# A change to a kernel

A Trainium2 kernel in raw Bass. Each change is traced through the code before it is run; then its result is given, and at the end why.

## The inputs

The reference program's inputs, by name, type and shape:

~~~text
r_dense_features: float32 [2048, 128]
ids: int32 [2048, 26]
tbl_0: float32 [1000, 128]
tbl_1: float32 [1000, 128]
tbl_2: float32 [1000, 128]
tbl_3: float32 [1000, 128]
tbl_4: float32 [1250, 128]
tbl_5: float32 [1250, 128]
tbl_6: float32 [125000, 128]
tbl_7: float32 [1000, 128]
tbl_8: float32 [1000, 128]
tbl_9: float32 [1000, 128]
tbl_10: float32 [1250, 128]
tbl_11: float32 [12500, 128]
tbl_12: float32 [1000, 128]
tbl_13: float32 [1000, 128]
tbl_14: float32 [1250, 128]
tbl_15: float32 [12500, 128]
tbl_16: float32 [1250, 128]
tbl_17: float32 [1000, 128]
tbl_18: float32 [1250, 128]
tbl_19: float32 [1000, 128]
tbl_20: float32 [1250, 128]
tbl_21: float32 [12500, 128]
tbl_22: float32 [1250, 128]
tbl_23: float32 [1000, 128]
tbl_24: float32 [1000, 128]
tbl_25: float32 [12500, 128]
W_top1: float32 [607, 512]
b_top1: float32 [512]
W_top2: float32 [512, 256]
b_top2: float32 [256]
W_top3: float32 [256, 1]
~~~

## The kernel

This version passes the check below.

~~~python
import concourse.bass as bass
from concourse import mybir
from contextlib import ExitStack
P = 128
D = 128
BATCH = 2048
TURNS = 8
SPAN = 2 * P
TABLES = 26
VECTORS = TABLES + 1
LOOKUP_TABLES = [0, 1, 2, 3, 7, 8, 9, 12, 13, 17]
LOOKUPS = len(LOOKUP_TABLES)
BLOCKS = 8
HOTS = 3
COUPLES = -(-LOOKUPS // 2)
BANK_LOADS = [len(range(n, COUPLES, 2)) for n in range(2)]
GATHER_TABLES = [t for t in range(TABLES) if t not in LOOKUP_TABLES]
GATHERS = len(GATHER_TABLES)
SLOT_VECTOR = [0] + [1 + t for t in GATHER_TABLES + LOOKUP_TABLES]
PACK = 4
PACKS = -(-GATHERS // PACK)
QUADS = 4
ROWS = P // QUADS
GROUP = ROWS // 2
HEIGHT = [2, 5, 8, 11, 14, 18, 20, 24, 26]
TRIPLES = len(HEIGHT)
OFFSET = [sum(HEIGHT[:t]) for t in range(TRIPLES)]
assert sum(HEIGHT) == P
COLS = 3
TERMS = COLS + 1
HIDDEN1, HIDDEN2 = 512, 256
CHUNKS1, CHUNKS2 = HIDDEN1 // P, HIDDEN2 // P
STEPS = CHUNKS1 + CHUNKS2 + 1
MID = LOOKUPS - 3
GSB_ITEMS, W1_ITEMS = 3, 4
ITEMS = LOOKUPS + TERMS
def build(nc, dense_t, gather_ids, lookup_ids, gather_tables, lookup_tables, w_terms, b1, w2, b2, w3, out):
    fp32, f32r, i32 = mybir.dt.float32, mybir.dt.float32r, mybir.dt.int32
    ACT = mybir.ActivationFunctionType
    ALU = mybir.AluOpType
    with ExitStack() as ctx:
        def sbuf(name, shape, dtype=fp32, stack=ctx):
            return stack.enter_context(nc.sbuf_tensor(name, shape, dtype))
        def psum(name, shape):
            return ctx.enter_context(nc.psum_tensor(name, shape, fp32))
        def sem(name):
            return ctx.enter_context(nc.semaphore(name))
        with ExitStack() as early:
            stage = sbuf("stage", [P, LOOKUPS - GSB_ITEMS, BLOCKS * D], stack=early)
        w1_high = sbuf("w1_high", [P, TERMS, HIDDEN1], f32r)
        w1_low = sbuf("w1_low", [P, TERMS, HIDDEN1], f32r)
        terms_high = sbuf("terms_high", [P, 2, TERMS, P], f32r)
        terms_low = sbuf("terms_low", [P, 2, TERMS, P], f32r)
        h1 = sbuf("h1", [P, CHUNKS1, SPAN])
        h2 = sbuf("h2", [P, CHUNKS2, SPAN])
        gsb = sbuf("gsb", [P, VECTORS, P])
        idx = sbuf("idx", [P, 2 * TURNS, GATHERS], i32)
        ids = [sbuf(f"ids{n}", [P, 2, SPAN], i32) for n in range(2)]
        rows = [sbuf(f"rows{b}", [P, GATHERS, D]) for b in range(2)]
        vecT = sbuf("vecT", [P, SPAN, VECTORS])
        terms = sbuf("terms", [P, 2, TERMS, P])
        y = sbuf("y", [1, SPAN])
        w2s = sbuf("w2s", [P, CHUNKS1, HIDDEN2])
        w3s = sbuf("w3s", [P, CHUNKS2])
        b1s = sbuf("b1s", [P, CHUNKS1])
        b2s = sbuf("b2s", [P, CHUNKS2])
        ident = sbuf("ident", [P, P])
        table_high = [sbuf(f"table_high{t}", [P, BLOCKS, D], f32r) for t in range(LOOKUPS)]
        table_low = [sbuf(f"table_low{t}", [P, BLOCKS, D], f32r) for t in range(LOOKUPS)]
        onehot = [sbuf(f"onehot{n}", [P, BLOCKS, SPAN], f32r) for n in range(HOTS)]
        row_number = sbuf("row_number", [P, BLOCKS])
        psI = [psum(f"psI{n}", [P, 2, SPAN]) for n in range(2)]
        psT = [psum(f"psT{n}", [P, 512]) for n in range(2)]
        psG = psum("psG", [P, 2, 512])
        psM = [psum(f"psM{n}", [P, 512]) for n in range(2)]
        idx_in = sem("idx_in")
        ids_in = [sem(f"ids_in{n}") for n in range(2)]
        dense_in = sem("dense_in")
        gathered = [[sem(f"gathered{b}_{k}") for k in range(PACKS)] for b in range(2)]
        constants_in = sem("constants_in")
        item_in = [sem(f"item_in{n}") for n in range(ITEMS)]
        ident_zeroed = sem("ident_zeroed")
        ident_ready = sem("ident_ready")
        row_number_ready = sem("row_number_ready")
        w_dense_ready = sem("w_dense_ready")
        item_high = sem("item_high")
        item_low = sem("item_low")
        ids_spread = [sem(f"ids_spread{n}") for n in range(2)]
        onehot_ready = sem("onehot_ready")
        looked_up = sem("looked_up")
        lookup_moved = sem("lookup_moved")
        dense_moved = sem("dense_moved")
        pack_ready = sem("pack_ready")
        scalar_packs = sem("scalar_packs")
        vector_packs = sem("vector_packs")
        gram_ready = sem("gram_ready")
        scalar_gram = sem("scalar_gram")
        vector_gram = sem("vector_gram")
        spread_in = [sem(f"spread_in{b}") for b in range(2)]
        high_ready = sem("high_ready")
        low_ready = sem("low_ready")
        mlp_ready = sem("mlp_ready")
        mlp_moved = sem("mlp_moved")
        y_stored = sem("y_stored")
        SPREAD = 16 * TRIPLES
        SP_TRIPLES = 5
        block = ctx.enter_context(nc.Block())
        def pack_slots(k):
            return min(PACK, GATHERS - k * PACK)
        V_PACKS = [[], list(range(1, PACKS, 2))]
        S_PACKS = [[k for k in range(PACKS) if k not in V_PACKS[b]] for b in range(2)]
        def pack_moved(turn, b, k):
            if k in V_PACKS[b]:
                each = [len(v) for v in V_PACKS]
                return vector_packs, turn * sum(each) + b * each[0] + V_PACKS[b].index(k) + 1
            each = [len(s) for s in S_PACKS]
            return scalar_packs, turn * sum(each) + b * each[0] + S_PACKS[b].index(k) + 1
        def pack_bank(b, k):
            return psT[k % 2] if b else psG[:, k % 2, :]
        stage_end = stage[:, W1_ITEMS:, :].rearrange("p t n -> p (t n)")
        gsb_flat = gsb[:, :, :].rearrange("p v s -> p (v s)")
        def item(n):
            flat = "p k d -> p (k d)"
            if n < LOOKUPS:
                raw = gsb_flat[:, n * 1024:(n + 1) * 1024] if n < GSB_ITEMS else stage[:, n - GSB_ITEMS, :]
                return raw, table_high[n][:, :, :].rearrange(flat), table_low[n][:, :, :].rearrange(flat)
            j = n - LOOKUPS
            return stage_end[:, j * HIDDEN1:(j + 1) * HIDDEN1], w1_high[:, j, :], w1_low[:, j, :]
        w_again = stage_end[:, TERMS * HIDDEN1:(TERMS + 1) * HIDDEN1]
        def load_table(queue, n):
            queue.dma_start(item(n)[0], lookup_tables[n]).then_inc(item_in[n], 16)
        def spread_triple(queue, b, t):
            flat = "p j s -> p (j s)"
            queue.dma_start(terms[OFFSET[t]:OFFSET[t] + HEIGHT[t], b, 0:COLS, :].rearrange(flat),
                            gsb[ROWS * b:ROWS * b + HEIGHT[t], COLS * t:COLS * (t + 1), :].rearrange(flat))\
                 .then_inc(spread_in[b], 16)
        @block.sync
        def _(sp):
            def load_ids(turn, q, first=False):
                if q >= 2 or not first:
                    sp.wait_ge(ids_spread[q % 2], turn * BANK_LOADS[q % 2] + q // 2)
                n = min(2, LOOKUPS - 2 * q)
                sp.dma_start(ids[q % 2][:, 0:n, :],
                             lookup_ids[turn:turn + 1, 2 * q:2 * q + n, :].to_broadcast([P, n, SPAN]))\
                  .then_inc(ids_in[q % 2], 16)
            def load_dense(turn):
                sp.dma_start(terms[:, :, COLS, :],
                             dense_t[:, turn * SPAN:(turn + 1) * SPAN].rearrange("d (b s) -> d b s", b=2))\
                  .then_inc(dense_in, 16)
            def spread(turn, b, triples=TRIPLES):
                sp.wait_ge(scalar_gram, turn * 2 + b + 1)
                sp.wait_ge(vector_gram, turn * 2 + b + 1)
                for t in range(triples):
                    spread_triple(sp, b, t)
            load_ids(0, 0, True)
            sp.dma_start(idx[:, :, :], gather_ids).then_inc(idx_in, 16)
            load_table(sp, 0)
            load_ids(0, 1, True)
            for n in range(2, LOOKUPS):
                load_table(sp, n)
            load_ids(0, 2)
            load_dense(0)
            sp.dma_start(w2s[:, :, :], w2.rearrange("(k p) n -> p k n", p=P)).then_inc(constants_in, 16)
            sp.dma_start(w3s[:, :], w3).then_inc(constants_in, 16)
            sp.dma_start(b1s[:, :], b1).then_inc(constants_in, 16)
            sp.dma_start(b2s[:, :], b2).then_inc(constants_in, 16)
            load_ids(0, 3)
            load_ids(0, 4)
            load_ids(1, 1)
            load_ids(1, 0)
            sp.wait_ge(item_low, LOOKUPS)
            for j in range(TERMS):
                n = LOOKUPS + j
                sp.dma_start(item(n)[0], w_terms[:, j, :]).then_inc(item_in[n], 16)
            sp.dma_start(w_again, w_terms[:, TERMS, :]).then_inc(item_in[ITEMS - 1], 16)
            def ids_and_spreads(turn, more):
                if more:
                    load_ids(turn + 1, 0)
                    load_ids(turn + 1, 3)
                    load_ids(turn + 1, 2)
                spread(turn, 0)
                if more:
                    load_ids(turn + 1, 4)
                spread(turn, 1, TRIPLES if more else SP_TRIPLES)
            def one_turn(turn, more):
                if more:
                    load_ids(turn + 1, 1)
                sp.wait_ge(low_ready, turn * 2)
                load_dense(turn)
                ids_and_spreads(turn, more)
            load_ids(1, 3)
            load_ids(1, 2)
            spread(0, 0)
            load_ids(1, 4)
            spread(0, 1)
            for turn in range(1, TURNS):
                one_turn(turn, turn < TURNS - 1)
        @block.gpsimd
        def _(pool):
            pool.memset(ident[:, :], 0.0).then_inc(ident_zeroed, 1)
            pool.iota(row_number[:, :], pattern=[[1, BLOCKS]], base=0, channel_multiplier=BLOCKS,
                      allow_small_or_imprecise_dtypes=True)\
                .then_inc(row_number_ready, 1)
            pool.wait_ge(ident_zeroed, 1)
            pool.affine_select(out=ident[:, :], in_=ident[:, :], compare_op=ALU.not_equal, fill=1.0,
                               base=0, pattern=[[-1, P]], channel_multiplier=1).then_inc(ident_ready, 1)
            pool.wait_ge(idx_in, 16)
            for turn in range(TURNS):
                for b in range(2):
                    for s, table in enumerate(gather_tables):
                        k = s // PACK
                        if turn and s % PACK == 0:
                            pool.wait_ge(pack_ready, (turn - 1) * (2 * PACKS) + b * PACKS + k + 1)
                        pool.indirect_dma_start(
                            out=rows[b][:, s, :], out_offset=None, in_=table,
                            in_offset=bass.IndirectOffsetOnAxis(ap=idx[:, 2 * turn + b, s:s + 1], axis=0),
                        ).then_inc(gathered[b][k], 16)
        @block.tensor
        def _(pe):
            def look_up(turn, u, first=False):
                if u >= 2:
                    pe.wait_ge(lookup_moved, turn * LOOKUPS + u - 1)
                if first:
                    pe.wait_ge(item_low, u + 1)
                pe.wait_ge(onehot_ready, turn * LOOKUPS + u + 1)
                o = psT[u % 2][:, 0:SPAN]
                for k in range(BLOCKS):
                    hot = onehot[u % HOTS][:, k, :]
                    pe.matmul(o, table_high[u][:, k, :], hot, start=k == 0, stop=False)
                    last = pe.matmul(o, table_low[u][:, k, :], hot, start=False, stop=k == BLOCKS - 1)
                last.then_inc(looked_up, 1)
            def transpose(turn, b, k, first=False):
                pe.wait_ge(gathered[b][k], (turn + 1) * (16 * pack_slots(k)))
                if k >= 2:
                    pe.wait_ge(*pack_moved(turn, b, k - 2))
                elif b == 0 and not first:
                    pe.wait_ge(scalar_gram, turn * 2)
                    pe.wait_ge(vector_gram, turn * 2)
                for s in range(pack_slots(k)):
                    last = pe.transpose(pack_bank(b, k)[:, s * P:(s + 1) * P], rows[b][:, k * PACK + s, :], ident[:, :])
                last.then_inc(pack_ready, 1)
            def gram_ready_to_go(turn, b):
                for k in range(max(0, PACKS - 3), PACKS):
                    pe.wait_ge(*pack_moved(turn, b, k))
                if b == 0:
                    pe.wait_ge(lookup_moved, turn * LOOKUPS + LOOKUPS)
                    pe.wait_ge(dense_moved, turn + 1)
                else:
                    pe.wait_ge(scalar_gram, turn * 2 + 1)
                    pe.wait_ge(vector_gram, turn * 2 + 1)
            def gram(b):
                for h in range(2):
                    for g in range(GROUP):
                        for q in range(QUADS):
                            at = b * P + ROWS * q + GROUP * h + g
                            last = pe.matmul(psG[ROWS * q:ROWS * q + VECTORS, h, g * VECTORS:(g + 1) * VECTORS],
                                             vecT[:, at, :], vecT[:, at, :], start=True, stop=True)
                    last.then_inc(gram_ready, 1)
            def layer1(m, c):
                if c == 0:
                    pe.wait_ge(high_ready, m * 2 + 2)
                    pe.wait_ge(mlp_moved, m * STEPS)
                    pe.wait_ge(item_low, ITEMS)
                    pe.wait_ge(constants_in, 16 * 4)
                elif c >= 2:
                    pe.wait_ge(mlp_moved, m * STEPS + c - 1)
                w = slice(c * P, (c + 1) * P)
                o = psM[c % 2][:, 0:SPAN]
                for j in range(TERMS):
                    pe.matmul(o, w1_high[:, j, w], terms_high[:, :, j, :], start=j == 0, stop=False)
                    pe.matmul(o, w1_low[:, j, w], terms_high[:, :, j, :], start=False, stop=False)
                if c == 0:
                    pe.wait_ge(low_ready, m * 2 + 2)
                for j in range(TERMS):
                    last = pe.matmul(o, w1_high[:, j, w], terms_low[:, :, j, :], start=False, stop=j == TERMS - 1)
                last.then_inc(mlp_ready, 1)
            def layer2(m, c, chunks):
                pe.wait_ge(mlp_moved, m * STEPS + max(chunks[-1] + 1, CHUNKS1 - 1 + c))
                for k in chunks:
                    last = pe.matmul(psM[c % 2][:, 0:SPAN], w2s[:, k, c * P:(c + 1) * P], h1[:, k, :],
                                     start=k == 0, stop=k == CHUNKS1 - 1)
                if chunks[-1] == CHUNKS1 - 1:
                    last.then_inc(mlp_ready, 1)
            def layer3(m):
                for k in range(CHUNKS2):
                    pe.wait_ge(mlp_moved, m * STEPS + CHUNKS1 + k + 1)
                    last = pe.matmul(psM[0][0:1, 0:SPAN], w3s[:, k:k + 1], h2[:, k, :],
                                     start=k == 0, stop=k == CHUNKS2 - 1)
                last.then_inc(mlp_ready, 1)
            pe.wait_ge(ident_ready, 1)
            def lookups_and_packs(turn, first=False):
                for u in range(MID):
                    look_up(turn, u, first)
                transpose(turn, 0, 0, first)
                transpose(turn, 0, 1, first)
                look_up(turn, MID, first)
                for k in range(2, PACKS):
                    transpose(turn, 0, k)
                for u in range(MID + 1, LOOKUPS):
                    look_up(turn, u, first)
            lookups_and_packs(0, True)
            gram_ready_to_go(0, 0)
            gram(0)
            for k in range(PACKS):
                transpose(0, 1, k)
            gram_ready_to_go(0, 1)
            gram(1)
            FIRST, SECOND = range(CHUNKS1 // 2), range(CHUNKS1 // 2, CHUNKS1)
            with pe.Fori(1, TURNS) as turn:
                lookups_and_packs(turn)
                layer1(turn - 1, 0)
                gram_ready_to_go(turn, 0)
                gram(0)
                for c in range(1, CHUNKS1):
                    layer1(turn - 1, c)
                transpose(turn, 1, 0)
                transpose(turn, 1, 1)
                layer2(turn - 1, 0, FIRST)
                for k in range(2, PACKS):
                    transpose(turn, 1, k)
                layer2(turn - 1, 0, SECOND)
                layer2(turn - 1, 1, range(CHUNKS1))
                gram_ready_to_go(turn, 1)
                gram(1)
                layer3(turn - 1)
            last_turn = TURNS - 1
            for c in range(CHUNKS1):
                layer1(last_turn, c)
            pe.wait_ge(mlp_moved, last_turn * STEPS + CHUNKS1)
            for c in range(CHUNKS2):
                layer2(last_turn, c, range(CHUNKS1))
            layer3(last_turn)
        def move_gram(move, b, h, q):
            at = ROWS * q + GROUP * h
            return move(gsb[ROWS * b:ROWS * b + VECTORS, :, at:at + GROUP],
                        psG[ROWS * q:ROWS * q + VECTORS, h, 0:GROUP * VECTORS]
                        .rearrange("f (g v) -> f v g", v=VECTORS))
        def pack_places(b, k):
            n = pack_slots(k)
            return (vecT[:, b * P:(b + 1) * P, 1 + k * PACK:1 + k * PACK + n],
                    pack_bank(b, k)[:, 0:n * P].rearrange("d (s p) -> d p s", s=n))
        @block.vector
        def _(dve):
            def make_onehot(turn, u, first=False):
                n = u // 2 % 2
                dve.wait_ge(ids_spread[n], turn * BANK_LOADS[n] + u // 4 + 1)
                if u >= HOTS:
                    dve.wait_ge(looked_up, turn * LOOKUPS + u - HOTS + 1)
                elif not first:
                    dve.wait_ge(looked_up, turn * LOOKUPS - ((LOOKUPS - 1 - u) % HOTS))
                dve.tensor_tensor(onehot[u % HOTS][:, :, :],
                                  psI[n][:, u % 2, :].unsqueeze(1).to_broadcast([P, BLOCKS, SPAN]),
                                  row_number[:, :].unsqueeze(2).to_broadcast([P, BLOCKS, SPAN]),
                                  ALU.is_equal).then_inc(onehot_ready, 1)
            def pack(turn, b, k):
                dve.wait_ge(pack_ready, turn * (2 * PACKS) + b * PACKS + k + 1)
                dve.tensor_copy(*pack_places(b, k)).then_inc(vector_packs, 1)
            def gram(turn, b, first=False):
                if not first:
                    dve.wait_ge(spread_in[b], turn * SPREAD)
                for h in range(2):
                    dve.wait_ge(gram_ready, turn * 4 + 2 * b + h + 1)
                    for q in (2, 3):
                        last = move_gram(dve.tensor_copy, b, h, q)
                last.then_inc(vector_gram, 1)
            def low_item(n):
                raw, high, low = item(n)
                if n == ITEMS - 1:
                    dve.wait_ge(item_in[n], 2 * 16)
                    dve.tensor_tensor(raw, raw, w_again, ALU.add).then_inc(w_dense_ready, 1)
                dve.wait_ge(item_high, n + 1)
                dve.tensor_tensor(low, raw, high.bitcast(fp32), ALU.subtract).then_inc(item_low, 1)
            def low_terms(m, b):
                dve.wait_ge(high_ready, m * 2 + b + 1)
                dve.tensor_tensor(terms_low[:, b, :, :], terms[:, b, :, :], terms_high[:, b, :, :].bitcast(fp32),
                                  ALU.subtract).then_inc(low_ready, 1)
            dve.wait_ge(row_number_ready, 1)
            for u in range(HOTS - 1):
                make_onehot(0, u, True)
                low_item(u)
            make_onehot(0, HOTS - 1, True)
            for u in range(HOTS, LOOKUPS):
                low_item(u - 1)
                make_onehot(0, u)
            low_item(LOOKUPS - 1)
            for u in range(HOTS):
                make_onehot(1, u)
            gram(0, 0, True)
            for k in V_PACKS[1]:
                pack(0, 1, k)
            gram(0, 1, True)
            for n in range(LOOKUPS, ITEMS):
                low_item(n)
            def one_turn(turn, more):
                for u in range(HOTS, LOOKUPS - 1):
                    make_onehot(turn, u)
                low_terms(turn - 1, 0)
                low_terms(turn - 1, 1)
                make_onehot(turn, LOOKUPS - 1)
                if more:
                    for u in range(HOTS):
                        make_onehot(turn + 1, u)
                gram(turn, 0)
                for k in V_PACKS[1]:
                    pack(turn, 1, k)
                gram(turn, 1)
            with dve.Fori(1, TURNS - 1) as turn:
                one_turn(turn, True)
            one_turn(TURNS - 1, False)
            low_terms(TURNS - 1, 0)
            low_terms(TURNS - 1, 1)
        @block.scalar
        def _(act):
            def spread_ids(turn, q, first=False):
                if q >= 2:
                    act.wait_ge(onehot_ready, turn * LOOKUPS + 2 * (q - 1))
                elif not first:
                    act.wait_ge(onehot_ready, turn * LOOKUPS - 2 * ((COUPLES - 1 - q) % 2))
                n = min(2, LOOKUPS - 2 * q)
                act.wait_ge(ids_in[q % 2], turn * (16 * BANK_LOADS[q % 2]) + 16 * (q // 2 + 1))
                n = min(2, LOOKUPS - 2 * q)
                act.activation(psI[q % 2][:, 0:n, :], ids[q % 2][:, 0:n, :], ACT.Copy).then_inc(ids_spread[q % 2], 1)
            def high_item(n):
                raw, high, _ = item(n)
                if n == ITEMS - 1:
                    act.wait_ge(w_dense_ready, 1)
                else:
                    act.wait_ge(item_in[n], 16)
                if n == LOOKUPS:
                    act.wait_ge(item_low, GSB_ITEMS + W1_ITEMS)
                act.activation(high, raw, ACT.Copy).then_inc(item_high, 1)
            def move_lookup(turn, u, first=False):
                act.wait_ge(looked_up, turn * LOOKUPS + u + 1)
                if u == 0 and not first:
                    act.wait_ge(gram_ready, turn * 4)
                act.activation(vecT[:, :, 1 + GATHERS + u], psT[u % 2][:, 0:SPAN], ACT.Copy)\
                   .then_inc(lookup_moved, 1)
            def move_dense(turn):
                act.wait_ge(dense_in, turn * 16 + 16)
                act.activation(vecT[:, :, 0].rearrange("d (b s) -> d b s", b=2), terms[:, :, COLS, :], ACT.Copy)\
                   .then_inc(dense_moved, 1)
            def pack(turn, b, k):
                act.wait_ge(pack_ready, turn * (2 * PACKS) + b * PACKS + k + 1)
                act.activation(*pack_places(b, k), ACT.Copy).then_inc(scalar_packs, 1)
            def gram(turn, b, first=False):
                if not first:
                    act.wait_ge(spread_in[b], turn * SPREAD)
                for h in range(2):
                    act.wait_ge(gram_ready, turn * 4 + 2 * b + h + 1)
                    for q in (0, 1):
                        last = move_gram(lambda to, of: act.activation(to, of, ACT.Copy), b, h, q)
                last.then_inc(scalar_gram, 1)
            def high_terms(m, b):
                act.wait_ge(spread_in[b], m * SPREAD + SPREAD)
                act.activation(terms_high[:, b, :, :], terms[:, b, :, :], ACT.Copy).then_inc(high_ready, 1)
            def relu1(m, c):
                act.wait_ge(mlp_ready, m * STEPS + c + 1)
                act.activation(h1[:, c, :], psM[c % 2][:, 0:SPAN], ACT.Relu, bias=b1s[:, c:c + 1])\
                   .then_inc(mlp_moved, 1)
            def relu2(m, c):
                act.wait_ge(mlp_ready, m * STEPS + CHUNKS1 + c + 1)
                act.activation(h2[:, c, :], psM[c % 2][:, 0:SPAN], ACT.Relu, bias=b2s[:, c:c + 1])\
                   .then_inc(mlp_moved, 1)
            def store_y(m):
                act.wait_ge(mlp_ready, m * STEPS + STEPS)
                act.wait_ge(y_stored, m * 16 + 16)
                act.activation(y[:, :], psM[0][0:1, 0:SPAN], ACT.Copy).then_inc(mlp_moved, 1)
                act.wait_ge(mlp_moved, m * STEPS + STEPS)
                act.dma_start(out[:, bass.ds(m * SPAN, SPAN)], y[:, :]).then_inc(y_stored, 16)
            act.sem_inc(y_stored, 16)
            load_table(act, 1)
            spread_ids(0, 0, True)
            high_item(0)
            spread_ids(0, 1, True)
            for n in range(1, 4):
                high_item(n)
            for u in range(MID):
                move_lookup(0, u, True)
                if u % 2 == 0 and u // 2 + 2 < COUPLES:
                    spread_ids(0, u // 2 + 2)
                if 4 + u < LOOKUPS:
                    high_item(4 + u)
            pack(0, 0, 0)
            pack(0, 0, 1)
            move_lookup(0, MID, True)
            spread_ids(1, 1)
            for k in range(2, PACKS):
                pack(0, 0, k)
            for u in range(MID + 1, LOOKUPS):
                move_lookup(0, u, True)
                if u == MID + 1:
                    spread_ids(1, 0)
                    move_dense(0)
            act.wait_ge(constants_in, 16 * 4)
            act.wait_ge(item_low, GSB_ITEMS)
            gram(0, 0, True)
            for k in S_PACKS[1]:
                pack(0, 1, k)
            spread_ids(1, 2)
            gram(0, 1, True)
            for n in range(LOOKUPS, ITEMS):
                high_item(n)
            act.wait_ge(item_low, ITEMS)
            def one_turn(turn, more):
                for u in range(MID):
                    move_lookup(turn, u)
                    if u % 2 == 0 and 3 <= u // 2 + 2 < COUPLES:
                        spread_ids(turn, u // 2 + 2)
                high_terms(turn - 1, 0)
                high_terms(turn - 1, 1)
                pack(turn, 0, 0)
                pack(turn, 0, 1)
                move_lookup(turn, MID)
                if more:
                    spread_ids(turn + 1, 1)
                for k in range(2, PACKS):
                    pack(turn, 0, k)
                for u in range(MID + 1, LOOKUPS):
                    move_lookup(turn, u)
                    if u == MID + 1:
                        move_dense(turn)
                        if more:
                            spread_ids(turn + 1, 0)
                relu1(turn - 1, 0)
                gram(turn, 0)
                for c in range(1, CHUNKS1):
                    relu1(turn - 1, c)
                for k in S_PACKS[1]:
                    pack(turn, 1, k)
                if more:
                    spread_ids(turn + 1, 2)
                relu2(turn - 1, 0)
                relu2(turn - 1, 1)
                gram(turn, 1)
                store_y(turn - 1)
                if not more:
                    act.wait_ge(vector_gram, turn * 2 + 2)
                    for t in range(SP_TRIPLES, TRIPLES):
                        spread_triple(act, 1, t)
            with act.Fori(1, TURNS - 1) as turn:
                one_turn(turn, True)
            one_turn(TURNS - 1, False)
            last_turn = TURNS - 1
            high_terms(last_turn, 0)
            high_terms(last_turn, 1)
            for c in range(CHUNKS1):
                relu1(last_turn, c)
            for c in range(CHUNKS2):
                relu2(last_turn, c)
            store_y(last_turn)
            act.wait_ge(y_stored, 16 * (TURNS + 1))
def kernel(**inputs):
    import numpy as np
    import concourse.bacc as bacc
    from concourse.bass_utils import run_bass_kernel_spmd
    nc = bacc.Bacc("TRN2", target_bir_lowering=False, num_devices=1)
    arrays = {}
    def give(name, a):
        a = np.ascontiguousarray(a)
        arrays[name] = a
        return nc.dram_tensor(name, a.shape, mybir.dt.from_np(a.dtype), kind="ExternalInput").ap()
    w1 = np.asarray(inputs["W_top1"])
    row_of_pair = {}
    for f in range(VECTORS):
        for g in range(f + 1, VECTORS):
            row_of_pair[f, g] = D + len(row_of_pair)
    w_terms = np.zeros((P, TERMS + 1, HIDDEN1), w1.dtype)
    for g in range(VECTORS):
        t, j = divmod(g, COLS)
        for f in range(g):
            u, v = sorted((SLOT_VECTOR[f], SLOT_VECTOR[g]))
            w_terms[OFFSET[t] + f, j] = w1[row_of_pair[u, v]]
    w_terms[:, COLS] = w1[:D]
    w_terms[:, COLS + 1] = w1[D + len(row_of_pair):]
    ids = np.asarray(inputs["ids"])
    def on_partitions(t):
        table = np.asarray(inputs[f"tbl_{t}"])
        padded = np.zeros((P * BLOCKS, D), table.dtype)
        padded[:len(table)] = table
        return padded.reshape(P, BLOCKS * D)
    out = nc.dram_tensor("y_out", (1, BATCH), mybir.dt.float32, kind="ExternalOutput").ap()
    build(nc,
          give("dense_t", np.asarray(inputs["r_dense_features"]).T),
          give("gather_ids", ids[:, GATHER_TABLES].reshape(2 * TURNS, P, GATHERS).transpose(1, 0, 2)),
          give("lookup_ids", ids[:, LOOKUP_TABLES].reshape(TURNS, SPAN, LOOKUPS).transpose(0, 2, 1)),
          [give(f"tbl_{t}", inputs[f"tbl_{t}"]) for t in GATHER_TABLES],
          [give(f"tbl_{t}", on_partitions(t)) for t in LOOKUP_TABLES],
          give("w_terms", w_terms),
          give("b1", np.asarray(inputs["b_top1"]).reshape(CHUNKS1, P).T),
          give("w2", inputs["W_top2"]),
          give("b2", np.asarray(inputs["b_top2"]).reshape(CHUNKS2, P).T),
          give("w3", np.asarray(inputs["W_top3"]).reshape(CHUNKS2, P).T),
          out)
    r = run_bass_kernel_spmd(nc, [arrays], core_ids=[0])
    return r.results[0]["y_out"].reshape(BATCH, 1)
~~~

## The check

Each version is built for the chip and then run in the instruction-level simulator with its race detector on. The run must end, and the outputs must be finite and agree with the reference within bounds. A version can fail by a data race, a semaphore race, a deadlock, NaN or inf, wrong values, a read of memory that it has not written, or a refusal by the build. The simulator fills memory that was never written with NaN and refuses most reads of bytes that still belong to an earlier tile. The race detector takes semaphore waits and drains, with what follows from them, as order. Queue order serves between TensorE's matmuls and transposes, except in the row-tile case below; on another engine it does not order a compute instruction's write after an earlier compute instruction's read, whatever the distance. It also counts as data races, when nothing orders them, two engines on one PSUM bank and 32-partition quadrant, reads included; two matmuls from different row tiles of one tiling mode into one bank and quadrant; and two Pool instructions in which different Q7 cores both read or both write the same 16 partitions, the cores being counted from each operand's start partition. A wait on an engine's compute instruction covers its earlier compute instructions. Most reads of SBUF or PSUM bytes last written under another tensor's name are refused, padding included.

## Change 1, to the kernel above

~~~diff
--- before.py
+++ after.py
@@ -32,8 +32,10 @@
 CHUNKS1, CHUNKS2 = HIDDEN1 // P, HIDDEN2 // P
 STEPS = CHUNKS1 + CHUNKS2 + 1
 MID = LOOKUPS - 3
-GSB_ITEMS, W1_ITEMS = 3, 4
 ITEMS = LOOKUPS + TERMS
+RAW = 4
+SPLIT_ORDER = list(range(RAW, LOOKUPS)) + list(range(RAW)) + list(range(LOOKUPS, ITEMS))
+SPLIT_AT = [SPLIT_ORDER.index(n) for n in range(ITEMS)]
 def build(nc, dense_t, gather_ids, lookup_ids, gather_tables, lookup_tables, w_terms, b1, w2, b2, w3, out):
     fp32, f32r, i32 = mybir.dt.float32, mybir.dt.float32r, mybir.dt.int32
     ACT = mybir.ActivationFunctionType
@@ -45,13 +47,13 @@
             return ctx.enter_context(nc.psum_tensor(name, shape, fp32))
         def sem(name):
             return ctx.enter_context(nc.semaphore(name))
+        w1_high = sbuf("w1_high", [P, TERMS, HIDDEN1], f32r)
         with ExitStack() as early:
-            stage = sbuf("stage", [P, LOOKUPS - GSB_ITEMS, BLOCKS * D], stack=early)
-        w1_high = sbuf("w1_high", [P, TERMS, HIDDEN1], f32r)
+            raw_w = sbuf("raw_w", [P, TERMS + 1, HIDDEN1], stack=early)
         w1_low = sbuf("w1_low", [P, TERMS, HIDDEN1], f32r)
+        h1 = sbuf("h1", [P, CHUNKS1, SPAN])
         terms_high = sbuf("terms_high", [P, 2, TERMS, P], f32r)
         terms_low = sbuf("terms_low", [P, 2, TERMS, P], f32r)
-        h1 = sbuf("h1", [P, CHUNKS1, SPAN])
         h2 = sbuf("h2", [P, CHUNKS2, SPAN])
         gsb = sbuf("gsb", [P, VECTORS, P])
         idx = sbuf("idx", [P, 2 * TURNS, GATHERS], i32)
@@ -59,13 +61,15 @@
         rows = [sbuf(f"rows{b}", [P, GATHERS, D]) for b in range(2)]
         vecT = sbuf("vecT", [P, SPAN, VECTORS])
         terms = sbuf("terms", [P, 2, TERMS, P])
-        y = sbuf("y", [1, SPAN])
+        y = sbuf("y", [P, SPAN // QUADS])
         w2s = sbuf("w2s", [P, CHUNKS1, HIDDEN2])
         w3s = sbuf("w3s", [P, CHUNKS2])
         b1s = sbuf("b1s", [P, CHUNKS1])
         b2s = sbuf("b2s", [P, CHUNKS2])
         ident = sbuf("ident", [P, P])
         table_high = [sbuf(f"table_high{t}", [P, BLOCKS, D], f32r) for t in range(LOOKUPS)]
+        with ExitStack() as early:
+            raw_table = [sbuf(f"raw_table{t}", [P, BLOCKS, D], stack=early) for t in range(LOOKUPS)]
         table_low = [sbuf(f"table_low{t}", [P, BLOCKS, D], f32r) for t in range(LOOKUPS)]
         onehot = [sbuf(f"onehot{n}", [P, BLOCKS, SPAN], f32r) for n in range(HOTS)]
         row_number = sbuf("row_number", [P, BLOCKS])
@@ -117,18 +121,14 @@
             return scalar_packs, turn * sum(each) + b * each[0] + S_PACKS[b].index(k) + 1
         def pack_bank(b, k):
             return psT[k % 2] if b else psG[:, k % 2, :]
-        stage_end = stage[:, W1_ITEMS:, :].rearrange("p t n -> p (t n)")
-        gsb_flat = gsb[:, :, :].rearrange("p v s -> p (v s)")
         def item(n):
-            flat = "p k d -> p (k d)"
             if n < LOOKUPS:
-                raw = gsb_flat[:, n * 1024:(n + 1) * 1024] if n < GSB_ITEMS else stage[:, n - GSB_ITEMS, :]
-                return raw, table_high[n][:, :, :].rearrange(flat), table_low[n][:, :, :].rearrange(flat)
+                return raw_table[n][:, :, :], table_high[n][:, :, :], table_low[n][:, :, :]
             j = n - LOOKUPS
-            return stage_end[:, j * HIDDEN1:(j + 1) * HIDDEN1], w1_high[:, j, :], w1_low[:, j, :]
-        w_again = stage_end[:, TERMS * HIDDEN1:(TERMS + 1) * HIDDEN1]
+            return raw_w[:, j, :], w1_high[:, j, :], w1_low[:, j, :]
         def load_table(queue, n):
-            queue.dma_start(item(n)[0], lookup_tables[n]).then_inc(item_in[n], 16)
+            queue.dma_start(raw_table[n][:, :, :].rearrange("p k d -> p (k d)"), lookup_tables[n])\
+                 .then_inc(item_in[n], 16)
         def spread_triple(queue, b, t):
             flat = "p j s -> p (j s)"
             queue.dma_start(terms[OFFSET[t]:OFFSET[t] + HEIGHT[t], b, 0:COLS, :].rearrange(flat),
@@ -156,23 +156,25 @@
             sp.dma_start(idx[:, :, :], gather_ids).then_inc(idx_in, 16)
             load_table(sp, 0)
             load_ids(0, 1, True)
-            for n in range(2, LOOKUPS):
+            for n in range(2, 6):
                 load_table(sp, n)
             load_ids(0, 2)
+            load_table(sp, 6)
+            load_table(sp, 7)
+            load_ids(0, 3)
+            load_table(sp, 8)
+            load_table(sp, 9)
             load_dense(0)
+            for j in range(TERMS):
+                sp.dma_start(raw_w[:, j, :], w_terms[:, j, :]).then_inc(item_in[LOOKUPS + j], 16)
+            sp.dma_start(raw_w[:, TERMS, :], w_terms[:, TERMS, :]).then_inc(item_in[ITEMS - 1], 16)
+            load_ids(0, 4)
             sp.dma_start(w2s[:, :, :], w2.rearrange("(k p) n -> p k n", p=P)).then_inc(constants_in, 16)
             sp.dma_start(w3s[:, :], w3).then_inc(constants_in, 16)
             sp.dma_start(b1s[:, :], b1).then_inc(constants_in, 16)
             sp.dma_start(b2s[:, :], b2).then_inc(constants_in, 16)
-            load_ids(0, 3)
-            load_ids(0, 4)
             load_ids(1, 1)
             load_ids(1, 0)
-            sp.wait_ge(item_low, LOOKUPS)
-            for j in range(TERMS):
-                n = LOOKUPS + j
-                sp.dma_start(item(n)[0], w_terms[:, j, :]).then_inc(item_in[n], 16)
-            sp.dma_start(w_again, w_terms[:, TERMS, :]).then_inc(item_in[ITEMS - 1], 16)
             def ids_and_spreads(turn, more):
                 if more:
                     load_ids(turn + 1, 0)
@@ -220,12 +222,18 @@
             def look_up(turn, u, first=False):
                 if u >= 2:
                     pe.wait_ge(lookup_moved, turn * LOOKUPS + u - 1)
-                if first:
-                    pe.wait_ge(item_low, u + 1)
+                if first and u < RAW:
+                    pe.wait_ge(item_in[u], 16)
+                elif first:
+                    pe.wait_ge(item_low, SPLIT_AT[u] + 1)
                 pe.wait_ge(onehot_ready, turn * LOOKUPS + u + 1)
                 o = psT[u % 2][:, 0:SPAN]
                 for k in range(BLOCKS):
                     hot = onehot[u % HOTS][:, k, :]
+                    if first and u < RAW:
+                        last = pe.matmul(o, raw_table[u][:, k, :], hot.bitcast(fp32),
+                                         start=k == 0, stop=k == BLOCKS - 1)
+                        continue
                     pe.matmul(o, table_high[u][:, k, :], hot, start=k == 0, stop=False)
                     last = pe.matmul(o, table_low[u][:, k, :], hot, start=False, stop=k == BLOCKS - 1)
                 last.then_inc(looked_up, 1)
@@ -282,10 +290,12 @@
                 if chunks[-1] == CHUNKS1 - 1:
                     last.then_inc(mlp_ready, 1)
             def layer3(m):
+                n = SPAN // QUADS
                 for k in range(CHUNKS2):
                     pe.wait_ge(mlp_moved, m * STEPS + CHUNKS1 + k + 1)
-                    last = pe.matmul(psM[0][0:1, 0:SPAN], w3s[:, k:k + 1], h2[:, k, :],
-                                     start=k == 0, stop=k == CHUNKS2 - 1)
+                    for q in range(QUADS):
+                        last = pe.matmul(psM[0][ROWS * q:ROWS * q + 1, 0:n], w3s[:, k:k + 1],
+                                         h2[:, k, q * n:(q + 1) * n], start=k == 0, stop=k == CHUNKS2 - 1)
                 last.then_inc(mlp_ready, 1)
             pe.wait_ge(ident_ready, 1)
             def lookups_and_packs(turn, first=False):
@@ -305,6 +315,7 @@
                 transpose(0, 1, k)
             gram_ready_to_go(0, 1)
             gram(1)
+            pe.wait_ge(item_low, LOOKUPS)
             FIRST, SECOND = range(CHUNKS1 // 2), range(CHUNKS1 // 2, CHUNKS1)
             with pe.Fori(1, TURNS) as turn:
                 lookups_and_packs(turn)
@@ -363,37 +374,40 @@
                     for q in (2, 3):
                         last = move_gram(dve.tensor_copy, b, h, q)
                 last.then_inc(vector_gram, 1)
+            def add_w_dense():
+                dve.wait_ge(item_in[ITEMS - 1], 2 * 16)
+                dve.tensor_tensor(raw_w[:, COLS, :], raw_w[:, COLS, :], raw_w[:, TERMS, :], ALU.add)\
+                   .then_inc(w_dense_ready, 1)
             def low_item(n):
                 raw, high, low = item(n)
-                if n == ITEMS - 1:
-                    dve.wait_ge(item_in[n], 2 * 16)
-                    dve.tensor_tensor(raw, raw, w_again, ALU.add).then_inc(w_dense_ready, 1)
-                dve.wait_ge(item_high, n + 1)
+                dve.wait_ge(item_high, SPLIT_AT[n] + 1)
                 dve.tensor_tensor(low, raw, high.bitcast(fp32), ALU.subtract).then_inc(item_low, 1)
             def low_terms(m, b):
                 dve.wait_ge(high_ready, m * 2 + b + 1)
                 dve.tensor_tensor(terms_low[:, b, :, :], terms[:, b, :, :], terms_high[:, b, :, :].bitcast(fp32),
                                   ALU.subtract).then_inc(low_ready, 1)
             dve.wait_ge(row_number_ready, 1)
-            for u in range(HOTS - 1):
+            for u in range(HOTS):
                 make_onehot(0, u, True)
+            for u in range(HOTS, LOOKUPS):
+                if RAW + u - HOTS < LOOKUPS:
+                    low_item(RAW + u - HOTS)
+                make_onehot(0, u)
+            add_w_dense()
+            for u in range(RAW):
                 low_item(u)
-            make_onehot(0, HOTS - 1, True)
-            for u in range(HOTS, LOOKUPS):
-                low_item(u - 1)
-                make_onehot(0, u)
-            low_item(LOOKUPS - 1)
-            for u in range(HOTS):
-                make_onehot(1, u)
+            make_onehot(1, 0)
+            make_onehot(1, 1)
             gram(0, 0, True)
             for k in V_PACKS[1]:
                 pack(0, 1, k)
+            make_onehot(1, 2)
             gram(0, 1, True)
-            for n in range(LOOKUPS, ITEMS):
-                low_item(n)
-            def one_turn(turn, more):
+            def one_turn(turn, more, first=False):
                 for u in range(HOTS, LOOKUPS - 1):
                     make_onehot(turn, u)
+                    if first and u - HOTS < TERMS:
+                        low_item(LOOKUPS + u - HOTS)
                 low_terms(turn - 1, 0)
                 low_terms(turn - 1, 1)
                 make_onehot(turn, LOOKUPS - 1)
@@ -404,7 +418,8 @@
                 for k in V_PACKS[1]:
                     pack(turn, 1, k)
                 gram(turn, 1)
-            with dve.Fori(1, TURNS - 1) as turn:
+            one_turn(1, True, True)
+            with dve.Fori(2, TURNS - 1) as turn:
                 one_turn(turn, True)
             one_turn(TURNS - 1, False)
             low_terms(TURNS - 1, 0)
@@ -426,8 +441,6 @@
                     act.wait_ge(w_dense_ready, 1)
                 else:
                     act.wait_ge(item_in[n], 16)
-                if n == LOOKUPS:
-                    act.wait_ge(item_low, GSB_ITEMS + W1_ITEMS)
                 act.activation(high, raw, ACT.Copy).then_inc(item_high, 1)
             def move_lookup(turn, u, first=False):
                 act.wait_ge(looked_up, turn * LOOKUPS + u + 1)
@@ -464,25 +477,24 @@
             def store_y(m):
                 act.wait_ge(mlp_ready, m * STEPS + STEPS)
                 act.wait_ge(y_stored, m * 16 + 16)
-                act.activation(y[:, :], psM[0][0:1, 0:SPAN], ACT.Copy).then_inc(mlp_moved, 1)
+                act.activation(y[:, :], psM[0][:, 0:SPAN // QUADS], ACT.Copy).then_inc(mlp_moved, 1)
                 act.wait_ge(mlp_moved, m * STEPS + STEPS)
-                act.dma_start(out[:, bass.ds(m * SPAN, SPAN)], y[:, :]).then_inc(y_stored, 16)
+                act.dma_start(out[bass.ds(m * QUADS, QUADS), :], y[0:P:ROWS, :]).then_inc(y_stored, 16)
             act.sem_inc(y_stored, 16)
             load_table(act, 1)
             spread_ids(0, 0, True)
-            high_item(0)
             spread_ids(0, 1, True)
-            for n in range(1, 4):
-                high_item(n)
+            high_item(SPLIT_ORDER[0])
+            high_item(SPLIT_ORDER[1])
             for u in range(MID):
                 move_lookup(0, u, True)
                 if u % 2 == 0 and u // 2 + 2 < COUPLES:
                     spread_ids(0, u // 2 + 2)
-                if 4 + u < LOOKUPS:
-                    high_item(4 + u)
+                high_item(SPLIT_ORDER[2 + u])
             pack(0, 0, 0)
             pack(0, 0, 1)
             move_lookup(0, MID, True)
+            high_item(SPLIT_ORDER[2 + MID])
             spread_ids(1, 1)
             for k in range(2, PACKS):
                 pack(0, 0, k)
@@ -492,7 +504,6 @@
                     spread_ids(1, 0)
                     move_dense(0)
             act.wait_ge(constants_in, 16 * 4)
-            act.wait_ge(item_low, GSB_ITEMS)
             gram(0, 0, True)
             for k in S_PACKS[1]:
                 pack(0, 1, k)
@@ -500,7 +511,6 @@
             gram(0, 1, True)
             for n in range(LOOKUPS, ITEMS):
                 high_item(n)
-            act.wait_ge(item_low, ITEMS)
             def one_turn(turn, more):
                 for u in range(MID):
                     move_lookup(turn, u)
@@ -578,7 +588,7 @@
         padded = np.zeros((P * BLOCKS, D), table.dtype)
         padded[:len(table)] = table
         return padded.reshape(P, BLOCKS * D)
-    out = nc.dram_tensor("y_out", (1, BATCH), mybir.dt.float32, kind="ExternalOutput").ap()
+    out = nc.dram_tensor("y_out", (TURNS * QUADS, SPAN // QUADS), mybir.dt.float32, kind="ExternalOutput").ap()
     build(nc,
           give("dense_t", np.asarray(inputs["r_dense_features"]).T),
           give("gather_ids", ids[:, GATHER_TABLES].reshape(2 * TURNS, P, GATHERS).transpose(1, 0, 2)),
~~~

### Trace

1. Hunks in order.
   - Constants: `RAW = 4`, `SPLIT_ORDER` = [4..9, 0..3, 10..13], `SPLIT_AT` its inverse.
   - SBUF: `stage` goes. `raw_w` is freed before `w1_low` and `h1`; `raw_table` is freed before `table_low`. `y` becomes [128, 64].
   - `item`, `load_table`: new raw names; `gsb` no longer stages tables.
   - SP: new load order; `sp.wait_ge(item_low, LOOKUPS)` removed.
   - PE: lookups 0..3 of turn 0 read `raw_table` in fp32; `layer3` is split over four quadrants; one `item_low` wait added before the loop.
   - DVE: `add_w_dense`, new low order, W1 lows moved into an unrolled turn 1.
   - ACT: new high order, three `item_low` waits removed, `store_y` reads 128 partitions.
   - Output is [32, 64].

2. Space and overlay. `raw_w` is 5*512*4 = 10240 bytes; `w1_low` (8192) plus `h1` (4096) covers it, ending before `terms_high`. `raw_w[:, j]` lies on `w1_low[:, j]`, and `raw_w[:, 4]` on `h1` chunks 0 and 1. Each `raw_table[t]` is 4096 bytes and lies exactly on `table_low[t]`. The old `stage` was 28672 bytes, covered by 8192+8192+4096+4096+4096, so the total only shrinks, by 768 bytes of `y`.

3. Is the in-place `low_item` sound? It reads `raw` and writes `low` on the same bytes, element on element, fp32 with two tensor inputs. The Trainium skill's vector page gives `tensor_tensor` no two-port mode, and its overlap hazard concerns partial overlap of single-source ops. At the read the bytes were last written as `raw_table` or `raw_w`, so the name agrees.

4. Who may still read raw bytes when low lands? For n = 0..3 PE reads `raw_table[u]` in turn 0. DVE reaches `low_item(0)` after `make_onehot(0, 9)`, which waited `looked_up` >= 9-3+1 = 7, so lookups 0..6 have finished. ACT's read is closed by `dve.wait_ge(item_high, SPLIT_AT[n] + 1)`. For n = 4..9 nothing on PE reads raw.

5. Do the counts agree with the order? DVE lows: u=3..8 give items 4..9, then 0..3, then 10..13 in turn 1. ACT highs: 4, 5 first; MID = 7 trips give indices 2..8, items 6,7,8,9,0,1,2; index 9 (item 3) follows lookup 7; then 10..13. Both match `SPLIT_ORDER`. PE at u=4 waits `item_low` 1, at u=9 waits 6. Tables 0..3 split are first needed in turn 1, behind `pe.wait_ge(item_low, LOOKUPS)`.

6. Can turn 0 lock? ACT needs tables 4 and 5, issued by SP ahead of `load_ids(0, 2)`; that waits `ids_spread[0]` 1, from `spread_ids(0, 0)`, already earlier on ACT. Table 6 follows. `load_ids(0, 3)` waits `ids_spread[1]` 1, also earlier. `load_ids(0, 4)` waits `ids_spread[0]` 2, from ACT after lookup 0.
   DVE `low_item(7)` waits `item_high` 4, after `move_lookup(0, 1)`, which needs only onehot 1. `low_item(9)` waits 6, after `move_lookup(0, 3)`; lookup 3 needs onehot 3, already made. Onehot 8 needs `ids_spread[0]` 3, after `move_lookup(0, 4)`; lookup 4 needs onehot 4 and `item_low` 1, both past. `low_item(3)` waits 10, after `move_lookup(0, 7)`; lookup 7 needs onehot 7 and `item_low` 4, both past.
   `add_w_dense` needs 32 on `item_in[13]`; both loads stand before `load_ids(0, 4)`.

7. Moved onehots of turn 1. `make_onehot(1, 0)` waits `looked_up` 10 and `ids_spread[0]` 4, which ACT gives at u=8. The third now follows the DVE packs: it waits `looked_up` 9 and `ids_spread[1]` 3. ACT's `spread_ids(1, 2)` needs `onehot_ready` 12, met before DVE's `gram(0, 0)`, and `ids_in[0]` 80, fed by `load_ids(1, 2)`, which SP issues before its first spread. The chain moves on.

8. Turn 1: DVE's low 10 waits `item_high` 11. ACT gives it after `gram(0, 1)`, whose PE and DVE partners do not depend on it. High 13 waits `w_dense_ready`, long given. `layer1(0, 0)` waits `item_low` 14, reached at u=6; onehot 6 of that turn needs `ids_spread[1]` 4, from ACT's trip u=2. `Fori(2, 7)` then covers turns 2..6, with turn 7 unrolled.

9. Removed waits. SP's wait guarded reuse of the staging area; `raw_w` now has no earlier occupant. ACT's wait on `GSB_ITEMS` guarded `gsb`, no longer a stage. ACT's final `item_low` wait guarded writes over `stage`; now only `h1` chunks 0 and 1 lie on raw bytes, and `relu1` waits `mlp_ready`, whose matmul followed `pe.wait_ge(item_low, ITEMS)`. That covers DVE's earlier `add_w_dense`.

10. `add_w_dense` writes `raw_w[:, 3]`; the later DVE read is ordered through `w_dense_ready`, ACT's high 13 and the `item_high` wait. Two DMAs share `item_in[13]`, but the only wait takes the full 32.

11. Raw lookup operands: `raw_table` fp32 and `hot.bitcast(fp32)` are both fp32, 256 columns, K = 128. `layer2` already runs fp32 matmuls of that width. `pe.wait_ge(item_in[u], 16)` orders the load; precision is at least that of the split.

12. `layer3` writes rows 0, 32, 64, 96, columns 0..63. The Trainium skill's PSUM page says that `first_mm` clears bits per bank and quadrant, so the four groups open at once stay apart. All use K = 128, one row tile, distinct column tiles.

13. Does `psM[0][:, 0:SPAN // QUADS]` read unwritten bytes? Rows outside the four were written by `layer2` c=0 on `psM[0]`, all 128 partitions, columns 0..255. The same page says that clearing touches bits, not data. Those values are finite, and the rows are not stored. PE's next write to the bank waits `mlp_moved`, incremented by this read.

14. `y[0:P:ROWS, :]` steps partitions in dim 0 only, [4, 64], matching `out[bass.ds(m * QUADS, QUADS), :]`. Row 4m+q column i is sample 256m+64q+i, the `h2` slice used. The DMA waits for the copy through `mlp_moved`; overwriting `y` waits `y_stored`.

15. Weighing: no fault stands. The riskiest access is the in-place `table_low[0..3]` write over `raw_table` still used by PE, closed by `looked_up` >= 7 in `make_onehot(0, 9)`. Next is the stale-row read in `store_y`, closed by `layer2` filling the bank. The forecast is a pass.

Verdict before the run: it passes the check (chance of passing: 87 in 100).

### Result

The version passed the check. It also gave the right result on a Trainium2 chip.

## Why change 1 passed

A near version deadlocked:

~~~text
DeadlockException: Deadlock detected!
simulate(): machine quiescent with 7 timeline(s) still parked — deadlock:
  Core 0: ACT waits for DVE, DVE waits for PE, PE waits for ACT.
  The program has branches, so an instruction said to be still to come may never run.
  Core 0: ACT is stuck at I-2772 (RegisterMove, just after kernel.py:444): item_low (Sem132) is 12 and must be >= 14. DVE I-2447 (TensorTensor, kernel.py:384) would add 1, but comes 1 instruction after I-2445, where DVE is stuck; 1 more instruction would add to it.
[cut]
~~~

From that version to this one:

~~~diff
--- before.py
+++ after.py
@@ -512,5 +512,4 @@
             for n in range(LOOKUPS, ITEMS):
                 high_item(n)
-            act.wait_ge(item_low, ITEMS)
             def one_turn(turn, more):
                 for u in range(MID):
~~~

The easiest break is the move of the W1 lows into DVE's `one_turn(1, True, True)`. There `low_item` for items 10 to 13 follows onehots 3 to 6 of turn 1, so `item_low` reaches 14 only once ACT has begun that turn.

The near version kept `act.wait_ge(item_low, ITEMS)` just before ACT's turns. Its message shows `item_low` at 12: items 10 and 11 were split after onehots 3 and 4. Likely DVE then stood at `make_onehot(1, 5)`, which waits `looked_up` >= 10 + 5 - 3 + 1 = 13. Lookup 2 of turn 1 waits `lookup_moved` >= 11, which only ACT's `move_lookup(1, 0)` gives, and that lies behind the wait. This closes the printed ring ACT, DVE, PE.

Removing the line is safe by the code. `raw_w` (10240 bytes) lies under `w1_low` and `h1` chunks 0 and 1, and no longer under `terms_high`, which ACT writes early in turn 1. ACT's first write there, `relu1`, waits `mlp_ready` from a matmul issued after `pe.wait_ge(item_low, ITEMS)`. The rule comes from code and message: a wait must not stand ahead of the engine's own work that feeds its increments.

The trace in hindsight. The forecast was right. Step 9 decided it: the removed ACT wait is replaced by PE's `pe.wait_ge(item_low, ITEMS)` ahead of `relu1`, and step 8 recounts `item_low` 14 at u=6. Step 15 ranked the in-place write to `table_low` as riskiest; the near run points instead to the late W1 lows and ACT's wait, whose ring the trace did not work out. The result settles the stale-row read in `store_y`, the four-quadrant `layer3` and the turn-0 order, and the chip run agrees.

To carry over. When increments are moved into a later turn that needs another engine's work, look for waits on the full count placed on that engine before the turn. When such a wait is dropped, recheck which reused bytes it guarded and which later wait now guards them.
